# A change to a kernel

A Trainium2 kernel in raw Bass. Each change is traced through the code before it is run; then its result is given, and at the end why.

## The inputs

From the reference program:

~~~python
kernel_name = 'mk_flamingo_gated_d1_seqx_r8_40e133'
~~~

The reference program's inputs, by name, type and shape:

~~~text
x: float32 [32, 128, 128]
ctx_1024: float32 [32, 128, 128]
g_xattn: float32 [1]
g_ffn: float32 [1]
L0_xattn_Wq_w: float32 [128, 128]
L0_xattn_Wq_b: float32 [128]
L0_xattn_Wk_w: float32 [128, 128]
L0_xattn_Wk_b: float32 [128]
L0_xattn_Wv_w: float32 [128, 128]
L0_xattn_Wv_b: float32 [128]
L0_xattn_Wo_w: float32 [128, 128]
L0_xattn_Wo_b: float32 [128]
L0_ffn_norm_scale: float32 [128]
L0_ffn_w_router: float32 [8, 128]
L0_ffn_w_up: float32 [8, 704, 128]
L0_ffn_w_down: float32 [8, 128, 352]
~~~

## The kernel

This version passes the check below. Parts that the changes do not touch are left out, as marked.

~~~python
import concourse.bass as bass
import numpy as np
from concourse import mybir
from contextlib import ExitStack
F32 = mybir.dt.float32
BF16 = mybir.dt.bfloat16
U32 = mybir.dt.uint32
I32 = mybir.dt.int32
ALU = mybir.AluOpType
ACT = mybir.ActivationFunctionType
AX = mybir.AxisListType
B, S, D = 32, 128, 128
# ... lines 13 to 16 left out
NCH = B // CH
CT = CH * S
# ... lines 19 to 25 left out
EW = 2 * H + HC * D
CAP = B * S + 128
# ... lines 28 to 31 left out
NT = -(-(2 * B * S + E * 127) // 128)
NT += -NT % R
RW = 132
NCA = 3 * 128
WARM1, WARM2 = 24, 12
NA = 5
TA = (2 * NA * CT - E * 127) // 128 // R * R
TILE0, TILES = (0, TA), (TA, NT - TA)
QA = TA // R
COUNT, PADS, PREFIX, TABLE = 384, 392, 400, 128
NEVER = 99.0
PAD_ROW = B * S
# ... lines 44 to 55 left out
def flamingo(nc, x, ctx_in, gates, consts, wqk, bqk, wv, bvb, wo, bob, nscale, wr, wup, wdn, tokrow, out):
    ctx = ExitStack()
    with ctx:
# ... lines 59 to 64 left out
        ident, cosT, sinT = con[:, 0:128], con[:, 128:256], con[:, 256:384]
# ... lines 66 to 80 left out
        ns_sb = sb("ns_sb", [128, 1])
        wr_sb = sb("wr_sb", [128, E])
        tok_sb = sb("tok_sb", [128, B, 2], U32)
        tg, silu_table = sb("tg", [128, 2]), sb("silu_table", [128, 1])
        mhalf = sb("mhalf", [128, 2, CH])
        x_sb = sb("x_sb", [128, B, D])
        ctx_sb = sb("ctx_sb", [128, 2, CH, D])
        xh = sb("xh", [128, CH, D])
# ... lines 89 to 96 left out
        mTs = sb("mTs", [NH, 2, NMAX, S], BF16)
        pt = sb("pt", [128, NH, S])
        oT = sb("oT", [128, NH // 4, S])
        rc = sb("rc", [128, NH])
        on, onT = sb("on", [128, D]), sb("onT", [128, D])
# ... lines 102 to 106 left out
        fscale, fbias = sb("fscale", [128, B]), sb("fbias", [128, B])
        xr = sb("xr", [128, 2, CH, 2, RW])
        nTs = sb("nTs", [128, CT])
# ... lines 110 to 143 left out
        ys = sb("ys", [128, R, D])
        yi, yc = sb("yi", [128, R], U32), sb("yc", [128, R])
        bank = [ctx.enter_context(nc.psum_tensor(f"bank{i}", [128, 512], F32)) for i in range(8)]
        SB, STB, PVB, SMALL, HB, PR = bank[0:2], bank[2:4], bank[4], bank[5], bank[6], bank[7]
        Y, TB = PR, HB
        heads_ps = HB[:, :].rearrange("p (h d) -> p h d", h=NH)
        mT_ps = SB[1][0:NH, 0:S]
# ... lines 151 to 155 left out
        a_cT, a_hq, a_hk, a_mq, a_mk, a_v = map(sem, ("a_cT", "a_hq", "a_hk", "a_mq", "a_mk", "a_v"))
        d_rq, d_rk, p_lq, p_lk, d_mh = map(sem, ("d_rq", "d_rk", "p_lq", "p_lk", "d_mh"))
# ... lines 158 to 161 left out
        pe_xT, pe_v, pe_nT, pe_r, pe_pos = map(sem, ("pe_xT", "pe_v", "pe_nT", "pe_r", "pe_pos"))
        a_tg, a_xh, a_xT, a_exp, a_aT, a_xn, a_nT, a_e = map(
            sem, ("a_tg", "a_xh", "a_xT", "a_exp", "a_aT", "a_xn", "a_nT", "a_e"))
        d_max, d_mT, d_rc, d_on, d_x1, d_q = map(sem, ("d_max", "d_mT", "d_rc", "d_on", "d_x1", "d_q"))
# ... lines 166 to 168 left out
        a_oT, pe_heads, d_bn, d_sc, d_tp, d_fs, d_ntg = map(
            sem, ("a_oT", "pe_heads", "d_bn", "d_sc", "d_tp", "d_fs", "d_ntg"))
# ... lines 171 to 175 left out
        pe_cnt, pe_ts, pe_tab, d_nt, d_ts, d_tab, d_tc = map(
            sem, ("pe_cnt", "pe_ts", "pe_tab", "d_nt", "d_ts", "d_tab", "d_tc"))
# ... lines 178 to 185 left out
        def there(n):
            return 0 <= n < NCH
        def real(b):
            return 0 <= b < B
        block = ctx.enter_context(nc.Block())
        @block.sync
        def _(sp):
# ... lines 193 to 223 left out
            def maxima(b):
                sp.wait_ge(d_mT, b + 1)
                t0 = (b % CH) * S
                for part in range(NMAX):
                    row = ROWS + part
                    sp.dma_start(qs[row:128:64, b // CH % 2, :, t0:t0 + S], mTs[:, b % 2, part, :])\
# ... lines 230 to 240 left out
            for dst, src in ((bv3[:, :], bvb), (bo_sb[:, :], bob), (wo_sb[:, :], wo), (ns_sb[:, :], nscale),
# ... lines 242 to 254 left out
            def ffn_weights(u):
                sp.dma_start(wf[:, u, 0:2 * H], wup[:, u * 2 * H:(u + 1) * 2 * H]).then_inc(wf_in, 16)
                n = u - (E - HC)
                if n >= 0:
                    rows_n = min(128, H - 128 * n)
                    sp.dma_start(wf[0:rows_n, :, 2 * H + n * D:2 * H + (n + 1) * D],
                                 wdn[128 * n:128 * n + rows_n, :].rearrange("p (e w) -> p e w", e=E)).then_inc(wf_in, 16)
            for b in range(B):
# ... lines 263 to 304 left out
            sp.wait_ge(scattered[0], 16 + 128 * ((NA + 1) // 2))
            sp.wait_ge(scattered[1], 16 + 128 * (NA // 2))
# ... lines 307 to 317 left out
        def _(pool):
# ... lines 319 to 323 left out
            def rotate_k(n):
# ... lines 325 to 329 left out
                for dst, tab in ((ka, cosT), (kb, sinT)):
                    last = nc.gpsimd.tensor_tensor(dst[:, :].rearrange("p (k s) -> p k s", k=CH),
                                                   cTs[:, :].rearrange("p (k s) -> p k s", k=CH),
                                                   tab.unsqueeze(1).to_broadcast([128, CH, S]), ALU.mult)
# ... lines 334 to 346 left out
            def scatter(c, k, kk):
                if k == 0 and kk == 0:
                    slots_ready(c)
                nc.gpsimd.indirect_dma_start(
                    out=slots_dram, out_offset=bass.IndirectOffsetOnAxis(ap=slu[:, c % 2, k, kk:kk + 1], axis=0),
                    in_=xr[:, c % 2, k, kk, :], in_offset=None).then_inc(scattered[c % 2], 16)
# ... lines 353 to 367 left out
            nc.gpsimd.memset(pad_sb[:, D:D + 1].bitcast(U32), PAD_ROW).then_inc(zeroed, 1)
# ... lines 369 to 382 left out
            for b in range(B):
# ... lines 384 to 440 left out
        def _(act):
            def normalise(n):
# ... lines 443 to 445 left out
                for k in range(CH):
                    last = nc.scalar.activation(xh[:, k, :], x_sb[:, CH * n + k, :], ACT.Identity,
                                                bias=nmr[:, k:k + 1], scale=rs[:, k:k + 1])
# ... lines 449 to 459 left out
                nc.scalar.activation(cTs[:, :], ps[:, :], ACT.Copy).then_inc(a_cT, 1)
            def high(n, t, ps):
                if n:
                    act.wait_ge(stack_in[(n - 1) % 2], STACKED * ((n - 1) // 2 + 1))
                act.wait_ge((pe_q, pe_k)[t], n + 1)
                nc.scalar.activation(parts[:, t, 0, :], ps[:, :], ACT.Identity, bias=bqk_sb[:, t:t + 1])\
                    .then_inc((a_hq, a_hk)[t], 1)
            def middle(n, t):
                act.wait_ge((d_rq, d_rk)[t], n + 1)
                nc.scalar.activation(parts[:, t, 1, :], r1[:, t, :], ACT.Copy).then_inc((a_mq, a_mk)[t], 1)
            def values(n, ps):
                act.wait_ge(pe_v, n + 1)
                if n >= 2:
                    act.wait_ge(pe_pv, 16 * (n - 1))
                nc.scalar.activation(v9[:, n % 2, :, :, 0:DK], ps[:, :].rearrange("p (k h d) -> p k h d", k=CH, h=NH),
                                     ACT.Copy).then_inc(a_v, 1)
            def exponent(b, g):
                act.wait_ge(pe_st, 4 * b + g + 1)
                if b:
                    act.wait_ge(pe_pv, 4 * (b - 1) + g + 1)
                nc.scalar.activation(pt[:, 4 * g:4 * g + 4, :], STB[g % 2][:, :].rearrange("p (h s) -> p h s", h=4),
                                     ACT.Exp, scale=SCORE_SCALE).then_inc(a_exp, 1)
            def heads_out(b):
                act.wait_ge(pe_pv, 4 * b + 4)
                if b:
                    act.wait_ge(pe_heads, b)
                nc.scalar.activation(oT[:, :, :].rearrange("p g s -> p (g s)"), PVB[:, :], ACT.Copy).then_inc(a_oT, 1)
            def attended(b):
                act.wait_ge(pe_aT, b + 1)
                if b:
                    act.wait_ge(pe_o, b)
                nc.scalar.activation(onT[:, :], SMALL[:, 0:D], ACT.Copy).then_inc(a_aT, 1)
            def rows(c, batches):
                act.wait_ge(d_sc2, c + 1)
                act.wait_ge(scattered[c % 2], 16 + 128 * (c // 2))
                for k in batches:
                    last = nc.scalar.activation(xr[:, c % 2, k, :, 0:D], x_sb[:, CH * c + k:CH * c + k + 1, :].to_broadcast([128, 2, D]),
                                                ACT.Identity, bias=nb2[:, k:k + 1], scale=rs2[:, c % 2, 1, k:k + 1])
                if CH - 1 in batches:
                    last.then_inc(a_xn, 1)
            def base(c):
                act.wait_ge(d_fs, c + 1)
                for b in range(CH * c, CH * (c + 1)):
                    last = nc.scalar.activation(x_sb[:, b, :], x_sb[:, b, :], ACT.Identity,
                                                bias=fbias[:, b:b + 1], scale=fscale[:, b:b + 1])
                last.then_inc(a_base, 1)
            def rows_transposed(c):
# ... lines 507 to 513 stand in the diff
            def stack_k_first(combos):
                for m in combos:
                    act.dma_start(ks[m:128:SLOT, 0, :, :], parts[:, 1, COMBO_K[m], :]).then_inc(stack_in[0], 16)
            act.dma_start(con[:, 0:NCA], consts[:, 0:NCA]).then_inc(c_in, 16)
            act.dma_start(wqk_sb[:, :, :], wqk).then_inc(c_in, 16)
            act.dma_start(bqk_sb[:, :], bqk).then_inc(c_in, 16)
            act.dma_start(gate_sb[:, :], gates).then_inc(g_in, 16)
            normalise(0)
            act.wait_ge(g_in, 16)
            nc.scalar.activation(tg[:, :], gate_sb[:, :], ACT.Tanh).then_inc(a_tg, 1)
            transposed_x(0, HB)
            transposed_ctx(0, PR)
            act.wait_ge(c_in, 16 * NW0)
            high(0, 0, STB[0])
            high(0, 1, STB[1])
            middle(0, 0)
            middle(0, 1)
            act.wait_ge(zeroed, 2)
            act.wait_ge(a_hk, 1)
            stack_k_first((0, 3, 5))
            act.wait_ge(a_mk, 1)
            stack_k_first((1, 4))
            normalise(1)
            act.wait_ge(p_lk, 1)
            stack_k_first((2,))
            act.wait_ge(w2_in, 16 * NW2)
            values(0, SMALL)
            transposed_x(1, HB)
            transposed_ctx(1, PR)
            high(1, 0, HB)
            high(1, 1, PR)
            middle(1, 0)
            for b in range(B):
                c, u = b // CH, b % CH
                if real(b - 1):
                    heads_out(b - 1)
                if real(b):
                    exponent(b, 0)
                    exponent(b, 1)
                if u == 0 and there(c + 1):
                    middle(c + 1, 1)
# ... lines 555 to 564 stand in the diff
                    rows_transposed(c - 1)
                if real(b):
                    exponent(b, 2)
                if real(b - 1):
                    attended(b - 1)
                if u == 0 and there(c - 2):
                    expert_exp(c - 2)
                if real(b):
                    exponent(b, 3)
                if u == 0 and there(c + 2):
                    normalise(c + 2)
                if u == 1 and there(c + 2):
                    transposed_ctx(c + 2, PR)
                if u == 1 and there(c - 1):
                    rows(c - 1, (0, 1))
                if u == 1 and c == NCH - 1:
# ... lines 581 to 592 stand in the diff
                if counts(2 * (t - 1)):
                    act.wait_ge(f_up, 2 * (t - 1))
                nc.scalar.activation(xT[:, r % 2, :], bank[4][:, 0:128], ACT.Identity, scale=ns_sb[:, 0:1])\
                    .then_inc(fa_x, 1)
            def gate(q, r):
                t = R * q + r
                act.wait_ge(f_up, 2 * t + 1)
                if counts(t - 1):
                    act.wait_ge(fd_h, t - 1)
                nc.scalar.activation(sg[:, r % 2, :], bank[2 * (r % 2)][:, 0:H], ACT.Silu).then_inc(fa_g, 1)
            def result(q, r):
                t = R * q + r
                act.wait_ge(f_y, t + 1)
                if counts(q):
                    act.wait_ge(sent[r], 16 * (q + 1))
                act.wait_ge(fd_i, t + 1)
                nc.scalar.activation(ys[:, r, :], Y[:, 0:D], ACT.Identity, scale=yc[:, r:r + 1]).then_inc(fa_y, 1)
            def routing(t):
                if t == 2:
                    rows(NCH - 1, (0, 1))
                if t == 3:
                    rows(NCH - 1, (2, 3))
                if t == 5:
                    rows_transposed(NCH - 1)
                if t == 7:
                    base(NCH - 1)
                if t == 9:
                    expert_exp(NCH - 1)
            heads_out(B - 1)
            rows_up(0, 0)
            attended(B - 1)
            rows_up(0, 1)
            nc.scalar.activation(silu_table[:, :], tg[:, 0:1], ACT.Silu)
            gate(0, 0)
            rows_up(0, 2)
            gate(0, 1)
            def body(q):
                for r in range(R):
                    if isinstance(q, int):
                        routing(R * q + r)
                    if is_tile(*tile_after(q, r, 3)):
                        rows_up(*tile_after(q, r, 3))
                    if is_tile(*tile_after(q, r, 2)):
                        gate(*tile_after(q, r, 2))
                    result(q, r)
            for q in range(QA):
                body(q)
# ... lines 640 to 643 left out
        def _(dve):
            def bias_parts():
                ch = Chain(dve, d_bo, 0)
                ch.link(nc.vector.tensor_tensor(bop[:, 0, :], SMALL[0:3, 0:D], bo_sb[:, :], ALU.add))
# ... lines 648 to 651 left out
                ch.link(nc.vector.tensor_scalar(bop[:, 0, :], bhigh[:, 0, :], ident[0:3, 0:1], None, ALU.mult))
                ch.link(nc.vector.scalar_tensor_tensor(bop[:, 1, :], bhigh[:, 1, :], ident[0:3, 1:2], bop[:, 0, :],
                                                       ALU.mult, ALU.add))
                nc.vector.scalar_tensor_tensor(bop3[:, :], bhigh[:, 2, :], ident[0:3, 2:3], bop[:, 1, :], ALU.mult, ALU.add)\
# ... lines 656 to 661 left out
            def variance(n):
                dve.wait_ge(d_stat, 2 * n + 1)
                for k in range(CH):
                    last = nc.vector.bn_aggr(mv[:, k, :], st6[:, k, :])
                last.then_inc(d_stat, 1)
            def widen(n):
                dve.wait_ge(d_stat, 2 * n + 2)
                nc.vector.tensor_scalar(ve[:, :], mv[:, :, 1], 1e-5, None, ALU.add).then_inc(d_ve, 1)
            def shift(n):
                dve.wait_ge(p_rs, n + 1)
                nc.vector.scalar_tensor_tensor(nmr[:, :], mv[:, :, 0], -1.0, rs[:, :], ALU.mult, ALU.mult)\
                    .then_inc(d_rs, 1)
            def rotate_q(n):
# ... lines 675 to 677 left out
                for dst, tab in ((qa, cosT), (qb, sinT)):
                    last = nc.vector.tensor_tensor(dst[:, :].rearrange("p (k s) -> p k s", k=CH),
                                                   xTs[:, :].rearrange("p (k s) -> p k s", k=CH),
                                                   tab.unsqueeze(1).to_broadcast([128, CH, S]), ALU.mult)
                last.then_inc(d_q, 1)
            def remainder(n, t, ps):
                dve.wait_ge((a_hq, a_hk)[t], n + 1)
                if n:
                    dve.wait_ge((p_lq, p_lk)[t], n)
                nc.vector.scalar_tensor_tensor(r1[:, t, :], ps[:, :], bqk_sb[:, t:t + 1], parts[:, t, 0, :],
                                               ALU.add, ALU.subtract).then_inc((d_rq, d_rk)[t], 1)
# ... lines 689 to 706 left out
            def divide(b):
# ... lines 708 to 710 left out
                nc.vector.tensor_tensor(on[:, :].rearrange("p (h d) -> p h d", h=NH), heads_ps[:, :, 0:DK],
                                        rc[:, :].unsqueeze(2).to_broadcast([128, NH, DK]), ALU.mult).then_inc(d_on, 1)
            def add_attention(b):
                dve.wait_ge(pe_o, b + 1)
                dve.wait_ge(a_xh, b // CH + 1)
                nc.vector.scalar_tensor_tensor(x_sb[:, b, :], SMALL[:, D:2 * D], tg[:, 0:1], x_sb[:, b, :],
# ... lines 717 to 737 left out
            def take_scores(c):
# ... lines 739 to 741 left out
                nc.vector.tensor_copy(sc[:, :, :], HB[:, 0:CH * E].rearrange("p (k e) -> p k e", k=CH)).then_inc(d_sc, 1)
# ... lines 743 to 763 left out
            def take_positions(c):
                dve.wait_ge(pe_pos, c + 1)
                nc.vector.tensor_tensor(tp[:, :, :], HB[:, 64:64 + CH * E].rearrange("p (k e) -> p k e", k=CH), ebase4,
                                        ALU.add).then_inc(d_tp, 1)
            def place_rows(c):
                dve.wait_ge(d_tp, c + 1)
# ... lines 770 to 773 left out
                nc.vector.tensor_copy(xr[:, c % 2, :, :, D:D + 1].bitcast(U32), tok_sb[:, CH * c:CH * c + CH, :].unsqueeze(3))
# ... lines 775 to 781 left out
            def probabilities(c, step):
# ... lines 783 to 788 left out
                if step == 2:
                    dve.wait_ge(d_pr, 2 * c + 2)
                    nc.vector.scalar_tensor_tensor(xr[:, c % 2, :, :, D + 1], ee[:, :, 0:2], tg[:, 1:2],
# ... lines 792 to 794 left out
            def tiles_counted(p):
                dve.wait_ge(pe_cnt, p + 1)
                n = (NA, NCH)[p]
# ... lines 798 to 819 left out
            def tiles_taken(p):
                n = TILES[p]
                m = (NA, NCH)[p]
# ... lines 823 to 835 left out
            def tiles_listed(p):
# ... lines 837 to 847 left out
                high = TB[0:1, TABLE + 4 * n:TABLE + 5 * n]
                nc.vector.tensor_scalar(firsts[:, 2 + t:2 + t + n], first, 16.0, None, ALU.mult)
                table.link(nc.vector.tensor_copy(lows[:, 2 + t:2 + t + n], low))
                nc.vector.tensor_tensor(gap1[:, 0:n], high, lows[:, 1 + t:1 + t + n], ALU.subtract)
                nc.vector.tensor_tensor(gap2[:, 0:n], high, lows[:, t:t + n], ALU.subtract)
# ... lines 853 to 863 left out
            variance(0)
            widen(0)
            nc.vector.memset(v9[:, :, :, :, DK:DK + 1], 1.0).then_inc(d_zero, 1)
            nc.vector.memset(xr[:, :, :, :, D + 2:RW], 0.0).then_inc(d_zero, 1)
# ... lines 868 to 872 left out
            shift(0)
            statistics(1)
            variance(1)
            widen(1)
            dve.wait_ge(c_in, 16 * NW0)
            rotate_q(0)
            remainder(0, 0, STB[0])
            remainder(0, 1, STB[1])
            shift(1)
            dve.wait_ge(w_in, 16 * NW1)
            nc.vector.tensor_copy(identb, ident)
            nc.vector.tensor_copy(upperb, upper)
            nc.vector.tensor_copy(onesb, ones).then_inc(cast, 1)
            dve.wait_ge(a_tg, 1)
            nc.vector.tensor_scalar(ntg[:, :], tg[:, 1:2], -1.0, None, ALU.mult).then_inc(d_ntg, 1)
            rotate_q(1)
            statistics(2)
            variance(2)
            widen(2)
            dve.wait_ge(w2_in, 16 * NW2)
            dve.wait_ge(pe_bo, 1)
            bias_parts()
            dve.wait_ge(d_ntg, 1)
            dve.wait_ge(d_zero, 5)
            dve.wait_ge(scattered[1], 16)
            for g in range(4):
                maximum(0, g)
            maximum_high(0)
            maximum_low(0)
            shift(2)
            for g in range(4):
                maximum(1, g)
            maximum_high(1)
            maximum_low(1)
            remainder(1, 0, HB)
            remainder(1, 1, PR)
            for b in range(B):
                c, u = b // CH, b % CH
                if real(b + 2):
                    maximum(b + 2, 0)
                if real(b + 2):
                    maximum(b + 2, 1)
                if u == 0 and there(c - 2):
                    choose_values(c - 2)
                if u == 3 and c == NCH - 1:
                    choose_values(c - 1)
                if u == 1 and there(c - 2):
                    probabilities(c - 2, 0)
# ... lines 921 to 937 stand in the diff
                    choose_experts(c - 1)
                    choose_masks(c - 1)
                    choose_sum(c - 1)
                if u == 1 and there(c - 2):
                    probabilities(c - 2, 2)
                    place_numbers(c - 2)
# ... lines 944 to 951 stand in the diff
                    scales2(c - 1)
# ... lines 953 to 962 stand in the diff
                    take_positions(c - 2)
                if u == 3 and there(c - 1) and c < NCH - 1:
                    take_scores(c - 1)
                if u == 2 and c == NCH - 1:
                    dve.wait_ge(pe_tab, 1)
                    take_scores(c - 1)
                if u == 3 and c == NCH - 1:
                    take_positions(c - 1)
                if b == CH * (NA + 1) + 2:
                    tiles_counted(0)
                if b == CH * (NA + 2) + 1:
                    tiles_spread(0)
                if b == CH * (NA + 2) + 2:
# ... lines 976 to 983 stand in the diff
                    statistics2(c - 1)
                if b == CH * (NA + 2) + 1:
                    tiles_taken(0)
            def result_rows(q, r):
                t = R * q + r
                dve.wait_ge(tile_in[r], 16 * (q + 1))
                if counts(q):
                    dve.wait_ge(sent[r], 16 * (q + 1))
                nc.vector.tensor_copy(yi[:, r:r + 1], xs[:, r, D:D + 1].bitcast(U32))
                nc.vector.tensor_copy(yc[:, r:r + 1], xs[:, r, D + 1:D + 2]).then_inc(fd_i, 1)
            def hidden(q, r):
                t = R * q + r
                dve.wait_ge(fa_g, t + 1)
                dve.wait_ge(f_up, 2 * t + 2)
                if counts(t - 1):
                    dve.wait_ge(f_hT, t - 1)
                nc.vector.tensor_tensor(hh[:, r % 2, :], sg[:, r % 2, :], bank[2 * (r % 2) + 1][:, 0:H], ALU.mult)\
                    .then_inc(fd_h, 1)
            def hidden_down(q, r):
                t = R * q + r
                dve.wait_ge(f_hT, t + 1)
                if counts(t - 1):
                    dve.wait_ge(f_y, t - 1)
                nfull = H // 128 * 128
                nc.vector.tensor_copy(hT[:, r % 2, 0:nfull], bank[5][:, 0:nfull])
                nc.vector.tensor_copy(hT[0:H - nfull, r % 2, nfull:nfull + 128], bank[5][0:H - nfull, nfull:nfull + 128])\
                    .then_inc(fd_hT, 1)
            def routing(t):
                c = NCH - 1
                if t == 1:
                    scales2(c)
                if t == 7:
                    take_scores(c)
                    choose_values(c)
                if t == 8:
                    choose_experts(c)
                if t == 9:
                    choose_masks(c)
                    choose_sum(c)
                if t == 11:
                    take_positions(c)
                    probabilities(c, 0)
                    place_rows(c)
                if t == 12:
                    probabilities(c, 1)
                    place(c)
                if t == 13:
# ... lines 1031 to 1042 left out
            sums(B - 1)
            probabilities(NCH - 2, 1)
            place(NCH - 2)
            divide(B - 1)
# ... lines 1047 to 1050 left out
            add_attention(B - 1)
            statistics1(B - 1)
            statistics2(NCH - 1)
            hidden(0, 0)
            hidden(0, 1)
            hidden_down(0, 0)
            def body(q):
                for r in range(R):
                    if isinstance(q, int):
                        routing(R * q + r)
                    if is_tile(*tile_after(q, r, 2)):
                        hidden(*tile_after(q, r, 2))
                    if is_tile(*tile_after(q, r, 3)):
                        result_rows(*tile_after(q, r, 3))
                    if is_tile(*tile_after(q, r, 1)):
                        hidden_down(*tile_after(q, r, 1))
            for q in range(QA):
                body(q)
            with dve.Fori(QA, NT // R - 1) as q:
                body(q)
            body(NT // R - 1)
        @block.tensor
        def _(pe):
            mm = nc.tensor.matmul
            def keep_warm(ps, n):
                for _ in range(n):
                    mm(ps[:, :], warm[:, 0:128], warm[:, :], start=True, stop=True)
            def transposes_x(n, ps):
                pe.wait_ge(a_xh, n + 1)
                if n >= 2:
                    pe.wait_ge(a_v, n)
                for k in range(CH):
                    last = nc.tensor.transpose(ps[:, k * S:(k + 1) * S], xh[:, k, :], ident)
                last.then_inc(pe_xT, 1)
            def transposes_ctx(n, ps):
                pe.wait_ge(ctx_in_[n % 2], 16 * (n // 2 + 1))
                if n >= 2:
                    pe.wait_ge(a_xT, n + 1)
                for k in range(CH):
                    last = nc.tensor.transpose(ps[:, k * S:(k + 1) * S], ctx_sb[:, n % 2, k, :], ident)
                last.then_inc(pe_cT, 1)
            def project_q(n, ps):
                pe.wait_ge(d_q, n + 1)
                if n >= 2:
                    pe.wait_ge(a_cT, n + 1)
                mm(ps[:, :], wqk_sb[:, 0, :], qa[:, :], start=True, stop=False)
                mm(ps[:, :], wqk_sb[:, 1, :], qb[:, :], start=False, stop=True).then_inc(pe_q, 1)
            def project_k(n, ps):
# ... lines 1099 to 1106 stand in the diff
                pe.wait_ge(a_cT, n + 1)
                if n:
                    pe.wait_ge(d_rk, n + 1)
                for k in range(CH):
                    last = mm(ps[:, k * D:(k + 1) * D], cTs[:, k * S:(k + 1) * S], wv_sb[:, :], start=True, stop=True)
                last.then_inc(pe_v, 1)
            def scores(b, g):
                c, t0 = b // CH, (b % CH) * S
                if g == 0 and b % CH == 0:
                    pe.wait_ge(stack_in[c % 2], STACKED * (c // 2 + 1))
                if 4 * b + g > 1:
                    pe.wait_ge(d_max, 4 * b + g - 1)
                if g == 1 and b:
                    pe.wait_ge(d_mT, b)
                for k in range(4):
                    i, row = 4 * (g // 2) + k, (g % 2) * 64
                    last = mm(SB[g % 2][:, k * S:(k + 1) * S], qs[row:row + ROWS, c % 2, i, t0:t0 + S],
                              ks[row:row + ROWS, c % 2, i, t0:t0 + S], start=True, stop=True)
                last.then_inc(pe_s, 1)
            def scores_by_key(b, g):
                c, t0 = b // CH, (b % CH) * S
                if g == 0:
                    pe.wait_ge(m_in[b % 2], 32 * (b // 2 + 1))
                if 4 * b + g > 1:
                    pe.wait_ge(a_exp, 4 * b + g - 1)
                for k in range(4):
                    i, row = 4 * (g // 2) + k, (g % 2) * 64
                    last = mm(STB[g % 2][:, k * S:(k + 1) * S], ks[row:row + 64, c % 2, i, t0:t0 + S],
                              qs[row:row + 64, c % 2, i, t0:t0 + S], start=True, stop=True)
                last.then_inc(pe_st, 1)
            def weighted_values(b, g):
                c = b // CH
                if g == 0:
                    pe.wait_ge(a_v, c + 1)
                    if b:
                        pe.wait_ge(a_oT, b)
                pe.wait_ge(a_exp, 4 * b + g + 1)
                for k in range(4):
                    last = mm(PVB[32 * k:32 * k + DK + 1, g * S:(g + 1) * S], v9[:, c % 2, b % CH, 4 * g + k, :],
                              pt[:, 4 * g + k, :], start=True, stop=True)
                last.then_inc(pe_pv, 1)
            def heads_by_query(b):
                pe.wait_ge(a_oT, b + 1)
# ... lines 1150 to 1155 stand in the diff
                    pe.wait_ge(d_sc, c)
                if u == 3 and c == NCH - 1:
                    pe.wait_ge(d_tp, c)
                if u == 0 and there(c - 2):
                    pe.wait_ge(d_tp, c - 1)
                if b == CH * (NA + 1) + 2:
                    pe.wait_ge(d_nt, 1)
                if b == CH * (NA + 2) + 1:
                    pe.wait_ge(d_tc, 3)
                if b == CH * (NA + 2) + 2:
                    pe.wait_ge(d_tab, 1)
                if b == 0:
                    pe.wait_ge(d_rq, 2)
                for g in range(NH // 4):
                    last = nc.tensor.transpose(HB[:, g * S:(g + 1) * S], oT[:, g, :], ident)
                last.then_inc(pe_heads, 1)
            def transpose_maximum(b):
                pe.wait_ge(d_max, 4 * b + 4)
                nc.tensor.transpose(mT_ps, nmx[:, b % 2, :], ident).then_inc(pe_mT, 1)
            def transpose_attended(b):
                pe.wait_ge(d_on, b + 1)
                if b:
                    pe.wait_ge(d_x1, b)
                nc.tensor.transpose(SMALL[:, 0:D], on[:, :], ident).then_inc(pe_aT, 1)
            def project_out(b):
# ... lines 1181 to 1195 stand in the diff
                pe.wait_ge(d_on, min(b, B))
                if c:
                    pe.wait_ge(d_tp, c)
                for k in range(CH):
                    last = mm(HB[:, k * E:(k + 1) * E], nTs[:, k * S:(k + 1) * S], wr_sb[:, :], start=True, stop=True)
                last.then_inc(pe_r, 1)
            def positions(c, b):
                pe.wait_ge(d_mb, c + 1)
                pe.wait_ge(d_on, min(b, B))
                for k in range(CH):
                    dst = HB[:, 64 + k * E:64 + (k + 1) * E]
                    mm(dst, upperb, mb[:, k, :], start=True, stop=False)
                    for kk in range(k):
                        mm(dst, onesb, mb[:, kk, :], start=False, stop=False)
                    last = mm(dst, onesb, carry[:, c, :], start=False, stop=True)
                last.then_inc(pe_pos, 1)
            def count_rows(p, b):
                pe.wait_ge(d_slot, (NA, NCH)[p])
                pe.wait_ge(d_on, min(b, B))
                n = (NA, NCH)[p]
                for k in range(n):
                    mm(TB[0:E, COUNT + k:COUNT + k + 1], carry[:, k + 1, :], onesb[:, 0:1], start=True, stop=True)
                mm(TB[0:1, PADS:PADS + E], onesb[:, 0:1], carry[:, n, :], start=True, stop=True).then_inc(pe_cnt, 1)
            def count_tiles(p, b):
                pe.wait_ge(d_nt, p + 1)
                pe.wait_ge(d_on, min(b, B))
                mm(TB[0:E, PREFIX:PREFIX + 1], upper[0:E, 0:E], ntf[:, :], start=True, stop=True).then_inc(pe_ts, 1)
            def list_tiles(p, b):
                pe.wait_ge(d_ts, p + 1)
                pe.wait_ge(d_on, min(b, B))
                mm(TB[0:1, TABLE:TABLE + 5 * TILES[p]], ones[0:E, 0:1], tabv[p][:, :, :].rearrange("p a t -> p (a t)"),
                   start=True, stop=True).then_inc(pe_tab, 1)
            pe.wait_ge(d_warm, 1)
            keep_warm(SB[0], WARM1)
            pe.wait_ge(c_in, 16 * NW0)
            transposes_x(0, HB)
            transposes_ctx(0, PR)
            project_q(0, STB[0])
            project_k(0, STB[1])
            pe.wait_ge(w_in, 16 * NW1)
            project_v(0, SMALL)
            pe.wait_ge(a_xT, 1)
            transposes_x(1, HB)
            pe.wait_ge(a_cT, 1)
            transposes_ctx(1, PR)
            pe.wait_ge(w2_in, 16 * NW2)
            pe.wait_ge(a_v, 1)
            mm(SMALL[0:3, 0:D], bv3[:, :], wo_sb[:, :], start=True, stop=True).then_inc(pe_bo, 1)
            pe.wait_ge(a_xT, 2)
            project_q(1, HB)
            pe.wait_ge(a_cT, 2)
            project_k(1, PR)
            pe.wait_ge(cast, 1)
            pe.wait_ge(d_zero, 5)
            for g in range(4):
                scores(0, g)
            transpose_maximum(0)
            for g in range(4):
                scores(1, g)
            transpose_maximum(1)
            pe.wait_ge(d_bo, 8)
            pe.wait_ge(d_rq, 1)
            pe.wait_ge(d_rk, 1)
            keep_warm(STB[0], WARM2)
            for b in range(B):
                c, u = b // CH, b % CH
                if real(b):
                    scores_by_key(b, 0)
                    scores_by_key(b, 1)
                if real(b + 2):
                    scores(b + 2, 0)
                    scores(b + 2, 1)
                if real(b - 1):
                    heads_by_query(b - 1)
                if u == 0 and there(c + 1):
# ... lines 1271 to 1282 stand in the diff
                    scores_by_key(b, 3)
                if real(b + 2):
                    scores(b + 2, 2)
                    scores(b + 2, 3)
                if real(b):
                    weighted_values(b, 1)
                if real(b - 1):
                    transpose_attended(b - 1)
# ... lines 1291 to 1299 stand in the diff
                    positions(c - 1, b)
                if u == 0 and there(c - 2):
                    positions(c - 2, b)
                if b == CH * (NA + 1) + 2:
                    count_rows(0, b)
                if b == CH * (NA + 2) + 1:
                    count_tiles(0, b)
                if b == CH * (NA + 2) + 2:
                    list_tiles(0, b)
                if real(b):
                    weighted_values(b, 2)
                    weighted_values(b, 3)
                if real(b + 2):
                    transpose_maximum(b + 2)
                if real(b - 1):
                    project_out(b - 1)
            pe.wait_ge(d_tab, 1)
            pe.wait_ge(wf_in, 16 * (E + HC))
            def experts_from(n):
                w = pe.value_load(word[0:1, bass.ds(n, 1)], min_val=0, max_val=8 ** 7 - 1)
                return [((w >> (3 * r)) & 7) * EW for r in range(7)]
            def transpose_tile(q, r):
                t = R * q + r
                pe.wait_ge(tile_in[r], 16 * (q + 1))
                if counts(t):
                    pe.wait_ge(fa_x, t)
                nc.tensor.transpose(bank[4][:, 0:128], xs[:, r, 0:D], ident).then_inc(f_x, 1)
            def up(q, r, w):
                t = R * q + r
                pe.wait_ge(fa_x, t + 1)
                if counts(t - 1):
                    pe.wait_ge(fd_h, t - 1)
                mm(bank[2 * (r % 2)][:, 0:H], xT[:, r % 2, :], wf_sb[:, bass.ds(w + H, H)], start=True, stop=True)\
                    .then_inc(f_up, 1)
                mm(bank[2 * (r % 2) + 1][:, 0:H], xT[:, r % 2, :], wf_sb[:, bass.ds(w, H)], start=True, stop=True)\
                    .then_inc(f_up, 1)
            def transpose_hidden(q, r):
                t = R * q + r
                pe.wait_ge(fd_h, t + 1)
                if counts(t):
                    pe.wait_ge(fd_hT, t)
                for n in range(HC):
                    w = min(128, H - 128 * n)
                    last = nc.tensor.transpose(bank[5][0:w, 128 * n:128 * n + 128], hh[:, r % 2, 128 * n:128 * n + w], ident)
                last.then_inc(f_hT, 1)
            def down(q, r, w):
                t = R * q + r
                pe.wait_ge(fd_hT, t + 1)
                if counts(t):
                    pe.wait_ge(fa_y, t)
                for n in range(HC):
                    wide = min(128, H - 128 * n)
                    last = mm(Y[:, 0:D], hT[0:wide, r % 2, 128 * n:128 * n + 128],
                              wf_sb[0:wide, bass.ds(w + 2 * H + n * D, D)], start=(n == 0), stop=(n == HC - 1))
# ... lines 1354 to 1360 stand in the diff
                    positions(NCH - 1, B)
                if t == 14:
                    count_rows(1, B)
                if t == 16:
                    count_tiles(1, B)
                if t == 19:
                    list_tiles(1, B)
                if t == 28:
                    pe.wait_ge(d_tab, 2)
            first = experts_from(0)
            heads_by_query(B - 1)
            transpose_tile(0, 0)
            transpose_attended(B - 1)
            transpose_tile(0, 1)
            up(0, 0, first[0])
            project_out(B - 1)
            transpose_tile(0, 2)
            up(0, 1, first[1])
            pe.wait_ge(d_x1, B)
            transpose_hidden(0, 0)
            transpose_tile(0, 3)
            up(0, 2, first[2])
            def body(q):
                w = experts_from(2 * q)
                for r in range(R):
                    if isinstance(q, int):
                        routing(R * q + r)
                    if r == 4:
                        w = experts_from(2 * q + 1)
                    down(q, r, w[r % 4])
                    if is_tile(*tile_after(q, r, 1)):
                        transpose_hidden(*tile_after(q, r, 1))
                    if is_tile(*tile_after(q, r, 4)):
                        transpose_tile(*tile_after(q, r, 4))
                    if is_tile(*tile_after(q, r, 3)):
                        up(*tile_after(q, r, 3), w[r % 4 + 3])
            for q in range(QA):
                body(q)
            with pe.Fori(QA, NT // R - 1) as q:
                body(q)
            body(NT // R - 1)
def lay_out(inp):
    f = np.float32
    half = D // 2
    a = {k: np.asarray(v) for k, v in inp.items()}
    def stacked(w):
        return w.reshape(NI, 2, DK, -1).transpose(1, 2, 0, 3).reshape(NH * DK, -1)
# ... lines 1408 to 1410 left out
    pos = np.arange(1, S + 1, dtype=f)[:, None]
    theta = f(10000.0) ** (f(-2.0) * np.arange(half, dtype=f) / f(D))
# ... lines 1413 to 1424 left out
    tok = np.repeat((np.arange(B)[None, :] * S + grid[:, None])[:, :, None], 2, axis=2)
# ... lines 1426 to 1428 left out
    return dict(
# ... lines 1430 to 1434 left out
        wup=a["L0_ffn_w_up"].transpose(2, 0, 1).reshape(D, E * 2 * H),
        wdn=a["L0_ffn_w_down"].transpose(2, 0, 1).reshape(H, E * D),
        tokrow=tok.astype(np.uint32))
def kernel(**inputs):
# ... lines 1439 to 1446 left out
    args["out"] = nc.dram_tensor("out_0", (B, S, D), F32, kind="ExternalOutput").ap()
# ... lines 1448 to 1450 left out
~~~

## The check

Each version is built for the chip and then run in the instruction-level simulator with its race detector on. The run must end, and the outputs must be finite and agree with the reference within bounds. A version can fail by a data race, a semaphore race, a deadlock, NaN or inf, wrong values, a read of memory that it has not written, or a refusal by the build. The simulator fills memory that was never written with NaN and refuses most reads of bytes that still belong to an earlier tile.

## Change 1, to the kernel above

~~~diff
--- before.py
+++ after.py
@@ -507,7 +507,7 @@
                 act.wait_ge(pe_nT, c + 1)
                 if c:
                     act.wait_ge(pe_r, c)
-                nc.scalar.activation(nTs[:, :], (PR, HB)[c // (NCH - 1)][:, :], ACT.Identity, scale=ns_sb[:, 0:1]).then_inc(a_nT, 1)
+                nc.scalar.activation(nTs[:, :], (PR if c == NCH - 2 else HB)[:, :], ACT.Identity, scale=ns_sb[:, 0:1]).then_inc(a_nT, 1)
             def expert_exp(c):
                 act.wait_ge(d_top, c + 1)
                 nc.scalar.activation(ee[:, :, :], sub[:, :, :], ACT.Exp).then_inc(a_e, 1)
@@ -555,10 +555,6 @@
                     values(c + 1, PR)
                 if u == 1 and there(c + 2):
                     transposed_x(c + 2, PR)
-                if u == 2 and there(c + 2):
-                    high(c + 2, 0, PR)
-                if u == 3 and there(c + 2):
-                    high(c + 2, 1, PR)
                 if u == 2 and there(c - 1) and c < NCH - 1:
                     rows(c - 1, (2, 3))
                 if u == 2 and c == NCH - 1:
@@ -581,12 +577,16 @@
                     rows(c - 1, (2, 3))
                 if u == 2 and there(c - 1) and c < NCH - 1:
                     rows_transposed(c - 1)
+                if u == 2 and there(c + 2):
+                    high(c + 2, 0, PR)
                 if u == 3 and c == NCH - 1:
                     expert_exp(c - 1)
                 if u == 3 and there(c + 2):
                     middle(c + 2, 0)
                 if u == 3 and there(c - 1):
                     base(c - 1)
+                if u == 3 and there(c + 2):
+                    high(c + 2, 1, PR)
             def rows_up(q, r):
                 t = R * q + r
                 act.wait_ge(f_x, t + 1)
@@ -921,17 +921,11 @@
                     place_rows(c - 2)
                 if real(b - 1):
                     sums(b - 1)
-                if u == 0 and there(c + 2) and c:
-                    shift(c + 2)
                 if u == 1 and there(c - 2):
                     probabilities(c - 2, 1)
                     place(c - 2)
                 if real(b - 1):
                     divide(b - 1)
-                if u == 2 and there(c + 2):
-                    remainder(c + 2, 0, PR)
-                if u == 3 and there(c + 2):
-                    remainder(c + 2, 1, PR)
                 if u == 0 and there(c - 2):
                     choose_experts(c - 2)
                 if u == 3 and c == NCH - 1:
@@ -944,8 +938,12 @@
                 if u == 0 and there(c - 2):
                     choose_masks(c - 2)
                     choose_sum(c - 2)
+                if u == 0 and there(c + 2) and c:
+                    shift(c + 2)
                 if real(b + 2):
                     maximum(b + 2, 2)
+                if u == 3 and there(c + 3):
+                    variance(c + 3)
                 if real(b + 2):
                     maximum(b + 2, 3)
                 if u == 1 and there(c - 1):
@@ -953,10 +951,14 @@
                 if u == 2 and there(c + 3):
                     statistics(c + 3)
                 if u == 3 and there(c + 3):
-                    variance(c + 3)
+                    widen(c + 3)
                 if real(b + 2):
                     maximum_high(b + 2)
                     maximum_low(b + 2)
+                if u == 2 and there(c + 2):
+                    remainder(c + 2, 0, PR)
+                if u == 3 and there(c + 2):
+                    remainder(c + 2, 1, PR)
                 if u == 1 and there(c + 2):
                     rotate_q(c + 2)
                 if u == 0 and there(c - 2):
@@ -976,8 +978,6 @@
                     tiles_listed(0)
                 if real(b - 1):
                     add_attention(b - 1)
-                if u == 3 and there(c + 3):
-                    widen(c + 3)
                 if real(b - 1):
                     statistics1(b - 1)
                 if u == 0 and there(c - 1):
@@ -1099,8 +1099,6 @@
                 pe.wait_ge(p_k, n + 1)
                 if n >= 2:
                     pe.wait_ge(d_rq, n + 1)
-                if n >= 3:
-                    pe.wait_ge(a_nT, n - 2)
                 mm(ps[:, :], wqk_sb[:, 2, :], ka[:, :], start=True, stop=False)
                 mm(ps[:, :], wqk_sb[:, 3, :], kb[:, :], start=False, stop=True).then_inc(pe_k, 1)
             def project_v(n, ps):
@@ -1150,6 +1148,8 @@
                 if b:
                     pe.wait_ge(d_on, b)
                 c, u = b // CH, b % CH
+                if u == 2 and there(c - 1) and c < NCH - 1:
+                    pe.wait_ge(a_nT, c)
                 if u == 3 and there(c - 1) and c < NCH - 1:
                     pe.wait_ge(d_sc, c)
                 if u == 2 and c == NCH - 1:
@@ -1181,15 +1181,16 @@
                 pe.wait_ge(a_aT, b + 1)
                 mm(SMALL[:, D:2 * D], onT[:, :], wo_sb[:, :], start=True, stop=False)
                 mm(SMALL[:, D:2 * D], onesb[0:3, :], bop3[:, :], start=False, stop=True).then_inc(pe_o, 1)
-            def transpose_rows(c):
+            def transpose_rows(c, b):
                 pe.wait_ge(a_xn, c + 1)
-                if c == NCH - 1:
-                    pe.wait_ge(d_tp, c)
-                pe.wait_ge(d_rq, min(c + 4, NCH))
-                pe.wait_ge(d_rk, min(c + 3, NCH))
-                pe.wait_ge(a_v, min(c + 3, NCH))
+                if c == NCH - 2:
+                    pe.wait_ge(a_v, NCH)
+                else:
+                    pe.wait_ge(d_on, min(b, B))
+                    if c:
+                        pe.wait_ge(d_tp, c)
                 for k in range(CH):
-                    last = nc.tensor.transpose((PR, HB)[c // (NCH - 1)][:, k * S:(k + 1) * S], xr[:, c % 2, k, 0, 0:D], ident)
+                    last = nc.tensor.transpose((PR if c == NCH - 2 else HB)[:, k * S:(k + 1) * S], xr[:, c % 2, k, 0, 0:D], ident)
                 last.then_inc(pe_nT, 1)
             def router(c, b):
                 pe.wait_ge(a_nT, c + 1)
@@ -1271,12 +1272,8 @@
                     project_v(c + 1, PR)
                 if u == 1 and there(c + 2):
                     transposes_x(c + 2, PR)
-                if u == 2 and there(c + 2):
-                    project_q(c + 2, PR)
-                if u == 3 and there(c + 2):
-                    project_k(c + 2, PR)
                 if u == 2 and c == NCH - 1:
-                    transpose_rows(c - 1)
+                    transpose_rows(c - 1, b)
                 if real(b):
                     weighted_values(b, 0)
                     scores_by_key(b, 2)
@@ -1291,9 +1288,13 @@
                 if u == 1 and there(c + 2):
                     transposes_ctx(c + 2, PR)
                 if u == 2 and there(c - 1) and c < NCH - 1:
-                    transpose_rows(c - 1)
+                    transpose_rows(c - 1, b)
+                if u == 2 and there(c + 2):
+                    project_q(c + 2, PR)
                 if u == 3 and there(c - 1) and c < NCH - 1:
                     router(c - 1, b)
+                if u == 3 and there(c + 2):
+                    project_k(c + 2, PR)
                 if u == 2 and c == NCH - 1:
                     router(c - 1, b)
                 if u == 3 and c == NCH - 1:
@@ -1354,7 +1355,7 @@
                 last.then_inc(f_y, 1)
             def routing(t):
                 if t == 4:
-                    transpose_rows(NCH - 1)
+                    transpose_rows(NCH - 1, B)
                 if t == 6:
                     router(NCH - 1, B)
                 if t == 10:
~~~

### Trace

1. The diff, hunk by hunk.
- ACT `rows_transposed`: the source bank was PR for c<7 and HB for c=7. It becomes PR for c == NCH-2 only, else HB.
- ACT loop: `high(c+2, 0, PR)` and `high(c+2, 1, PR)` move to late in iterations u=2 and u=3.
- DVE loop: `shift` moves behind `choose_sum`. The two `remainder` calls move behind `maximum_low`. `variance` moves between maxima 2 and 3, and `widen` moves in front of `maximum_high`.
- PE `project_k`: the wait on a_nT is dropped.
- PE `heads_by_query`: gains a wait on a_nT when its own u is 2.
- PE `transpose_rows(c, b)`: the waits on a_v and d_tp change, a wait on d_on is new, those on d_rq and d_rk are dropped, and the bank choice is new.
- PE loop: `project_q` and `project_k` move behind `transpose_rows` and `router`. Calls pass b.
- PE `routing`: t=4 passes B.

2. Constants. A bank is 512 columns and `ps[:, k * S:(k + 1) * S]` with S=128 fills one for k in range(CH). That gives CH=4 and NCH=8. HB = TB = bank[6] and PR = Y = bank[7]. NA=5.

3. Bank choice, both sides. Chunk 6 goes through PR, chunks 0 to 5 and 7 through HB, and writer and reader use the same expression. Chunks 0 to 5 are therefore new in HB, which also carries heads, scores, positions and the tile tables. Each of those neighbours needs an order.

4. Before the new transposes, first trip: b=6, c=1, chunk 0. `heads_by_query(5)` has written HB this iteration. `transpose_rows(0, 6)` waits `d_on >= 6`, which `divide(5)` raises after reading `heads_ps`. No positions exist yet, so no d_tp wait is needed. A middle trip is b=18, c=4, chunk 3: the waits are d_on >= 18 and d_tp >= 3. The last HB position block is `positions(2)`, issued at b=16, and its reader is the third increment of d_tp. The front side is closed.

5. After the transposes, does the next heads write wait for ACT's read? At loop b=4c+3 the call is `heads_by_query(4c+2)`, whose own u is 2. It now has `pe.wait_ge(a_nT, c)`, and a_nT reaches c when chunk c-1 has been copied to nTs. For b=7 this is a_nT >= 1, for b=19 it is a_nT >= 4, and for b=27 it is a_nT >= 6. That wait covers heads, but only from the following iteration. Anything else that PE puts in HB in the same u=2 iteration would come before it.

6. Which PE calls write HB later in a u=2 iteration? `project_q` writes PR. `router` is u=3 for c<7, and `positions` for a middle chunk is u=0. What remains is `if b == CH * (NA + 1) + 2: count_rows(0, b)`, which is b = 4*6+2 = 26. There c=6 and u=2, so `u == 2 and there(c - 1) and c < NCH - 1` holds too (6 < 7), and `transpose_rows(5, 26)` runs in that same iteration, into HB since 5 is not NCH-2.

7. PE order at b=26 after `transpose_attended(25)`:
- `transpose_rows(5, 26)` fills HB columns 0..511 and increments pe_nT to 6.
- `project_q(8)` is not issued, since there(8) is false.
- `count_rows(0, 26)` waits `d_slot >= 5` and `d_on >= 26`, then writes `TB[0:E, COUNT + k...]` for k=0..4, columns 384 to 388, and `TB[0:1, PADS:PADS + E]` from column 392.

Those columns belong to the k=3 block of the transposed rows.

8. Does either wait order these matmuls behind ACT's copy? The reader is `nc.scalar.activation(nTs[:, :], ... HB ...)` after `act.wait_ge(pe_nT, 6)`. It raises a_nT to 6. d_on >= 26 is already met before `transpose_rows(5, 26)`, which waits for the same value. d_slot >= 5 concerns chunks 0 to 4; the printed DVE order has `place_numbers(4)` at b=25. Neither semaphore can depend on a read that starts only after pe_nT=6: DVE's `divide(25)` and `place_numbers(4)` both precede it. No a_nT wait stands between the two calls. The first is in `heads_by_query(26)` at b=27, after the damage.

9. Effect. PE and ACT access bank 6, quadrant 0, with nothing ordering them. The Trainium skill's PSUM page says two engines on the same bank and quadrant at once raise a collision, and that software must guard by bank and quadrant. Here even the bytes overlap. ACT may take counts instead of normalised values for the first E partitions in block 3. DVE's `tiles_counted(0)` may also read HB, after pe_cnt, while ACT still reads it. Before the change chunk 5 went through PR, so the pair did not meet.

10. The other tile steps. `count_tiles(0)` at b=29 and `list_tiles(0)` at b=30 fall in c=7, where `transpose_rows(6, 30)` uses PR. Its wait a_v >= 8 covers the last PR reader, `values(7)`. Chunk 7 at t=4 uses HB with d_on >= 32 and d_tp >= 7, and `count_rows(1)` at t=14 comes after `router` at t=6, which waits a_nT >= 8. These close.

11. Could a cycle stop the run earlier? At u=2, `project_q` needs d_q from u=1, and the calls in front of it need a_xn and d_on, neither of which needs the late `high` or `remainder`. DVE `maximum_high` presumably depends on `transpose_maximum(b+2)`, later on PE; its body is left out. PE does not need `remainder(c+2, 0)` to reach it: only `project_k` at u=3 waits for the `d_rq` value that it raises. There, ACT's `high(c+2, 0, PR)` ended the previous ACT iteration after pe_q, so d_rq is reachable. At u=3, `high(c+2, 1, PR)` comes after `base(c-1)`, and DVE's `remainder` after it waits a_hk. PE's next `project_v` waits d_rk. No cycle appears.

12. PR without the a_nT wait in `project_k`. Chunks 0 to 5 no longer touch PR, so nothing is owed there. `shift(c+2)` still precedes `statistics(c+3)`, whose d_stat increment `variance(c+3)` waits for before it rewrites mv, and `widen` keeps its d_stat wait. These moves are ordered.

13. Weighing. The sole fault found is at b=26: `count_rows(0, 26)` overwrites HB columns from 384 while ACT's chunk-5 copy is unordered with it. It holds on every schedule as a missing order, and a race detector should report it before any output comparison. Wrong values would be its consequence. The forecast is a data race in PSUM.

Verdict before the run: it fails with a data race (chance of passing: 4 in 100).

### Result

The version failed with a data race.

~~~text
PsumBankConflict: PSUM bank conflict (core 0): Activation READ(bank6) and the earlier PE WRITE(bank6) both use PSUM bank 6, partitions 0-31, and nothing orders them: the earlier instruction is PE instruction #1813 and engine Activation is only synchronized with PE instructions through #1807.
Prior Instruction I-8602 :  PE Matmult out=[dt.float32@bank6_set+392:[[512, 1], [1, 8]]] in=[dt.bfloat16@carry_set+40:[[72, 128], [1, 8]], dt.bfloat16@conb_set+256:[[384, 128], [1, 1]]] start_tensor_calc=True stop_tensor_calc=True tile_size=(128, 32) tile_position=(0, 0)  update:S[pe_cnt]++1
Current Instruction I-3230 : ACT Activation wait:S[pe_r]>=5 out=[dt.float32@nTs_set:[[512, 128], [1, 512]]] in=[dt.float32@bank6_set:[[512, 128], [1, 512]], 0, dt.float32@ns_sb_set:[[1, 128], [1, 1]], 0] func=ActivationFunctionType.Identity  update:S[a_nT]++1
~~~

## Trying a fix

Steps 6 to 9 found this: the earlier write at bank6+392 is the PADS matmul of `count_rows(0, 26)`, PE #1813. ACT's chunk-5 copy, waiting `pe_r` >= 5, is ordered with PE only through #1807. The counts need a wait for `a_nT` 6.

~~~diff
--- before.py
+++ after.py
@@ -1212,4 +1212,5 @@
                 last.then_inc(pe_pos, 1)
             def count_rows(p, b):
+                pe.wait_ge(a_nT, (NA + 1, NCH)[p])
                 pe.wait_ge(d_slot, (NA, NCH)[p])
                 pe.wait_ge(d_on, min(b, B))
~~~

At b=26 `a_nT` reaches 6 once ACT has copied chunk 5, so both the count matmuls and DVE's read after `pe_cnt` follow it. ACT's copy itself waits only for `transpose_rows(5, 26)` and `router(4)`, both earlier on PE, as are the PE calls that ACT's work in front of it waits for, so no cycle forms. At t=14 the value 8 is already covered by `router` at t=6. What remains is a second fault hidden in b=27 to 31 or in the tile phase, such as an order resting on left-out lines. Chance of passing: 87 in 100.

The patched version passed the check.

The run confirms that the wait for `a_nT` 6 orders the count matmuls behind ACT's copy, in the simulator; the patched version was not run on a chip. It is a cure that keeps every line of the change. It gives up any overlap of `count_rows(0, 26)` and the PE calls after it with that copy. At p = 1 the wait for 8 adds no order.

## Why change 1 failed

Two engines that use one PSUM bank and quadrant need an order between them, whichever bytes they touch. The rule comes from the message and from the Trainium skill's PSUM page. Before the change, chunk 5 went through PR, so ACT's copy and `count_rows(0, 26)` used different banks. On a chip a collision raises an error and can give the reader wrong data, and the counts may replace transposed rows before ACT copies them.

The trace in hindsight. The forecast before the first run was right, and steps 6 to 8 decided it: they named the iteration, the two accesses and the missing order. The side remark in step 9 on `tiles_counted(0)` reading HB beside ACT belongs to the same gap. The repair closes it, since that read waits for `pe_cnt`, which now follows `a_nT` >= 6. Step 8 rests for `d_slot` on the left-out body of `place_numbers`, and step 11 on the left-out `maximum_high`. The patched version keeps the moved calls and ran to its end, which settles the doubt about deadlock in step 11 for the simulator.

To carry over. When a change moves a tile to another PSUM bank, list every access to that bank under all its names (here HB, TB and `heads_ps`), including those that run in one iteration only. Check that any two accesses by different engines to one quadrant of it are ordered, whichever comes first, by a direct wait or through a chain of waits.
